# A change to a kernel

A Trainium2 kernel in raw Bass. Each change is traced through the code before it is run; then its result is given, and at the end why.

## The inputs

From the reference program:

~~~python
kernel_name = 'mk_perceiver_d1_seqx_r4_b6d09a'
~~~

The reference program's inputs, by name, type and shape:

~~~text
x: float32 [1, 128, 512]
ctx_2048: float32 [1, 12544, 512]
L0_xattn_Wq: float32 [512, 2048]
L0_xattn_Wk: float32 [512, 2048]
L0_xattn_Wv: float32 [512, 2048]
L0_xattn_Wo: float32 [2048, 512]
L0_attn_log_decay: float32 [16]
L0_attn_Wq: float32 [512, 512]
L0_attn_Wk: float32 [512, 512]
L0_attn_Wv: float32 [512, 512]
L0_attn_Wo: float32 [512, 512]
L0_attn_Wg1: float32 [512, 32]
L0_attn_Wg2: float32 [32, 512]
L0_attn_norm_w: float32 [512]
L0_ffn_w1: float32 [2048, 512]
L0_ffn_b1: float32 [2048]
L0_ffn_ln_g: float32 [2048]
L0_ffn_ln_b: float32 [2048]
L0_ffn_w2: float32 [512, 2048]
L0_ffn_b2: float32 [512]
~~~

## The kernel

This version passes the check below. Parts that the changes do not touch are left out, as marked.

~~~python
from contextlib import ExitStack
import concourse.bass as bass
from concourse import mybir
P = 128
D = 512
KC = D // P
H = 16
HD = 128
SKV = 12544
CT = 2
CW = CT * P
NCH = SKV // CW
CHW = KC * CW + CT * D
PW = CHW // H
QW = 4 * PW
F = 2048
AH = 16
AHD = D // AH
WP = 16
EPS = 1e-5
# ... lines 21 to 23 left out
BLK = 2 * P
# ... lines 25 to 30 left out
MAGIC = 1.5 * 2.0 ** 23
# ... lines 32 to 37 left out
AX = mybir.AxisListType
# ... lines 39 to 47 left out
STEPS = make_steps()
NS = len(STEPS)
def user(c, last):
    of = [k for k, (_, a, w) in enumerate(STEPS) if a <= c < a + w]
    return of[-1] if last else of[0]
# ... lines 53 to 59 left out
def window(k):
    _, a, w = STEPS[k]
# ... lines 62 to 67 left out
def block_in(k, slot):
    _, a, w = STEPS[k]
    return next(c for c in range(a, a + w) if ring_slot(c) == slot)
def perceiver_layer(nc, x_d, ctx_d, qk_d, vo_d, aw_d, wg1_d, wg2_d, w12_d, ld_d, normw_d, b1_d,
                    lng_d, lnb_d, b2_d, ident_d, diff_d, mask_d, out_d):
    es = ExitStack()
    with es:
# ... lines 75 to 78 left out
        def sem(name):
            return es.enter_context(nc.semaphore(name))
# ... lines 81 to 94 left out
        wter = sb("wter", 2 * D, BF16)
        ident = sb("ident", P)
        identb = sb("identb", P, BF16)
        ld = sb("ld", AH)
# ... lines 99 to 103 left out
        rl = sb("rl", 2)
        wabs = sb("wabs", 2 * WP)
        wsc = sb("wsc", 8)
        st = sb("st", 64)
        mhalf = sb("mhalf", AH)
# ... lines 109 to 113 left out
        tern = bulk[:, 0:WP * D].bitcast(BF16)
        b1b, lngb = (bulk[:, WP * D + n * F:WP * D + (n + 1) * F] for n in range(2))
        ring_vo = bulk[:, VO:VO + NVO * SL]
        aw_q, lnbb = (pt[:, n * 2 * F:(n + 1) * 2 * F].bitcast(F32) for n in range(2))
        b2b, nwb = wst[:, 0:D], wst[:, D:2 * D]
        aw_k, aw_v, aw_o = (nring[:, n * KC * D:(n + 1) * KC * D] for n in range(3))
        xin, x1 = (nring[:, 3 * KC * D + n * D:3 * KC * D + (n + 1) * D] for n in range(2))
# ... lines 121 to 125 left out
        ms = late[:, 8 * P:8 * P + 4 * AH]
        x2 = prob[:, 5 * D:6 * D]
# ... lines 128 to 142 left out
        def slot(k, n=1):
            return acc[:, k * D:(k + n) * D]
        def h_rows_t(n):
            return prob[:, n * D // 2:(n + 1) * D // 2].bitcast(BF16)
# ... lines 147 to 149 left out
            if n == 1:
                return bulk16[:, at:at + P]
            return bulk16[:, at:at + n * stride * SLOT].rearrange("p (n s) -> p n s", s=stride * SLOT)[:, :, 0:P]
        def t_part(c, lo):
            at = ring_slot(c) * SLOT + lo * 7 * BLK
            return bulk16[:, at:at + 7 * BLK]
        def whole_slot(ring, c):
            return ring[:, ring_slot(c) * SLOT:(ring_slot(c) + 1) * SLOT]
        def q_part(e, lo, blk=0, n=1):
            at = 2 * TRW + ((e * 2 + lo) * 7 + blk) * BLK
            return bulk16[:, at:at + n * BLK]
        def n_part(c, lo, blk):
            at = ring_slot(c) * SLOT + (lo * 7 + blk) * BLK
            return nring16[:, at:at + BLK]
        ps_s = pb("ps_s", 1024)
        ps_t = pb("ps_t", 1024)
        ps_v = pb("ps_v", 1024)
        ps_w = pb("ps_w", 1024)
        ps_u, ps_a = ps_v[:, 0:D], ps_v[:, D:2 * D]
        ps_b, ps_c = ps_w[:, 0:D], ps_w[:, D:2 * D]
        val_a, val_e = ps_v[:, D - BLK:D], ps_v[:, D:D + BLK]
# ... lines 171 to 176 stand in the diff
            return ps_s[:, D:D + cols(k)]
        def bank_e(k):
            return ps_s[:, D - cols(k):D]
        def bank_b(k):
            return ps_t[:, D - cols(k):D]
        def bank_d(k):
            return ps_t[:, D:D + cols(k)]
        def row_of(g):
            return (ps_w, ps_v)[g][:, D - BLK:D + BLK]
        def heads_of(k):
            return 2 * STEPS[k][0], 2 * STEPS[k][0] + 1
        def visit(k):
            return sum(e == STEPS[k][0] for e, _, _ in STEPS[:k])
        def alphas(k):
            return sum(visit(i) > 0 for i in range(k + 1))
        def vo_slot(f):
            return ring_vo[:, (f % NVO) * SL:(f % NVO + 1) * SL]
        def last_step(e):
            return max(k for k, step in enumerate(STEPS) if step[0] == e)
        Q_ORDER = [h for k in range(NP) for h in heads_of(k)]
        ABS_AT, QUANT_AT = 10, 50
        in_x = sem("in_x")
        in_const = sem("in_const")
        in_qk = [sem(f"in_qk{k}") for k in range(4)]
        in_vo = [sem(f"in_vo{k}") for k in range(NVO)]
        in_ctx = sem("in_ctx")
        in_nt = [sem(f"in_nt{g}") for g in range(2)]
        in_pt = [sem(f"in_pt{g}") for g in range(2)]
        in_w = [sem(f"in_w{k}") for k in range(2)]
        out_w = [sem(f"out_w{k}") for k in range(2)]
        in_tern = sem("in_tern")
        in_aw = sem("in_aw")
        in_aw2 = [sem(f"in_aw2{n}") for n in range(3)]
        in_bc = sem("in_bc")
        half_set = sem("half_set")
# ... lines 212 to 217 stand in the diff
        q_mm = sem("q_mm")
        q_cp = sem("q_cp")
        qk_mm = sem("qk_mm")
        q_even = sem("q_even")
        q_odd = sem("q_odd")
        q_sum = sem("q_sum")
        q_hi = sem("q_hi")
        q_lo = sem("q_lo")
        seeded = sem("seeded")
        t_sum = sem("t_sum")
        ctx_hi = sem("ctx_hi")
        ctx_lo = sem("ctx_lo")
        s1_done = sem("s1_done")
        s5_done = sem("s5_done")
        s6_done = sem("s6_done")
        s7_done = sem("s7_done")
        s3_done = sem("s3_done")
        s2_done = sem("s2_done")
        s4_done = sem("s4_done")
        a_copied = sem("a_copied")
        e_copied = sem("e_copied")
# ... lines 239 to 270 left out
        dec_m = sem("dec_m")
        rl_done = sem("rl_done")
        un_done = sem("un_done")
        ut_mm = sem("ut_mm")
        ut_cp = sem("ut_cp")
        o_mm = sem("o_mm")
        o_cp = sem("o_cp")
        out_mm = sem("out_mm")
        x2_done = sem("x2_done")
        p_mm = sem("p_mm")
        a_exp = sem("a_exp")
        a_silu = sem("a_silu")
        g1_cp = sem("g1_cp")
        sc_mm = sem("sc_mm")
        sc_dec = sem("sc_dec")
        ao_mm = sem("ao_mm")
        an_done = sem("an_done")
        at_mm = sem("at_mm")
        at_cp = sem("at_cp")
        ap_mm = sem("ap_mm")
        f_q = sem("f_q")
# ... lines 292 to 298 stand in the diff
        h_norm = sem("h_norm")
# ... lines 300 to 306 stand in the diff
        block = es.enter_context(nc.Block())
        def prep_at(k):
            return next((c for c in range(NCH) if SPLIT_AT[c] == k), None)
        def turned(engine, c):
            engine.wait_ge(in_nt[c % 2], 16 * (c // 2 + 1))
        def p_at(k, g, lo=0, blk=0):
            return (8 * WIN * P if g else 0) + (lo * (4, 3)[g] + blk) * cols(k)
        def pt_at(k):
            return (k % 2) * 2 * 7 * WIN * P
        def pp_part(k, lo, blk, n=1):
            at = p_at(k, blk // GROUP, lo, blk % GROUP)
            return pp[:, at:at + n * cols(k)]
        def prob_part(k, blk, n=1):
            return prob[:, (blk + 1) * cols(k):(blk + 1 + n) * cols(k)]
        def prob_of(k, g):
            return prob_part(k, (V21, V12)[g], 2)
        def scores_of(k, g):
            n = cols(k)
            return (ps_s, ps_t)[g][:, D - n:D + n]
        def nmax_of(k, g, before=0):
            at = (visit(k) - before) % 2 * H + heads_of(k)[g]
# ... lines 328 to 334 left out
        def _(sp):
# ... lines 336 to 359 left out
            sp.dma_start(ident[:, :], ident_d).then_inc(in_x, 16)
# ... lines 361 to 372 left out
            def store_w(n):
                sp.wait_ge(w_quant, n + 1)
                sp.dma_start(tern_d[n], wter[:, (n % 2) * D:(n % 2 + 1) * D]).then_inc(out_w[n % 2], 16)
# ... lines 376 to 412 left out
            sp.dma_start(ld[:, :], ld_d.rearrange("(o n) -> o n", o=1).to_broadcast([P, AH])).then_inc(in_const, 16)
            sp.dma_start(wg1[:, :], wg1_d).then_inc(in_const, 16)
            sp.dma_start(wg2[0:AHD, :], wg2_d).then_inc(in_const, 16)
# ... lines 416 to 426 left out
            for n in range(2):
                sp.wait_ge(out_w[n], 16 * WP)
                sp.dma_start(tern[:, n * WP * D:(n + 1) * WP * D].rearrange("p (n d) -> p n d", d=D),
                             tern_d[n * WP:(n + 1) * WP].rearrange("n p d -> p n d")).then_inc(in_tern, 16)
            for dst, src, n in ((nwb, normw_d, D), (b1b, b1_d, F), (lngb, lng_d, F), (lnbb, lnb_d, F), (b2b, b2_d, D)):
                sp.dma_start(dst, src.rearrange("(o n) -> o n", o=1).to_broadcast([P, n])).then_inc(in_bc, 16)
# ... lines 433 to 436 left out
        def _(pool):
            nc.gpsimd.memset(mhalf[:, :], -0.5).then_inc(half_set, 1)
            pool.wait_ge(half_set, 1)
            def rsqrt_guess(n, out, var, w):
                pool.wait_ge(lnx, n)
                nc.gpsimd.tensor_tensor(out, var, mhalf[:, 0:w], ALU.pow).then_inc(lna, 1)
            rsqrt_guess(1, st[:, 9:10], st[:, 8:9], 1)
# ... lines 444 to 446 left out
            def sum_t(j, at=None):
# ... lines 448 to 450 left out
                for dst, a, b in ((T1, B12, B11), (T2, B22, T1), (T3, B22, B12), (T4, B21, T2)):
                    nc.gpsimd.tensor_tensor(piece(stage, dst), piece(stage, a), piece(stage, b),
                                            ALU.subtract).then_inc(t_sum, 1)
                    sums_t[0] += 1
                    pool.wait_ge(t_sum, sums_t[0])
            totals = [0]
            def sums(k):
                if not visit(k):
                    return
                pool.wait_ge(al_done, alphas(k))
                h = heads_of(k)[0]
                total = lsum[:, h:h + 2]
                for b, op in ((alpha, ALU.mult), (rsum, ALU.add)):
                    nc.gpsimd.tensor_tensor(total, total, b[:, h:h + 2], op).then_inc(l_done, 1)
                    totals[0] += 1
                    pool.wait_ge(l_done, totals[0])
            sum_t(0)
            for k in range(NS):
                found = prep_at(k + 1)
                if k:
                    sums(k - 1)
                if found is not None:
                    sum_t(found, k)
                if k == ABS_AT + 2 * WP + 1:
                    pool.wait_ge(w_sum, 1)
# ... lines 476 to 485 stand in the diff
            nc.scalar.activation(xt[:, :], ps_s[:, 0:D], ACT.Copy).then_inc(ytc, 1)
            def q_copy(ii):
                act.wait_ge(q_mm, ii + 1)
                if ii:
                    act.wait_ge(qk_mm, 2 * ii)
                nc.scalar.activation(qt[:, :], ps_c[:, BLK:2 * BLK], ACT.Copy).then_inc(q_cp, 1)
            def q_out(ii):
                act.wait_ge(qk_mm, 2 * ii + 1)
                if ii >= 2:
                    act.wait_ge(q_lo, ii)
                nc.scalar.activation(q_piece(2 * ii), ps_u[:, :], ACT.Copy, scale=Q_SCALE).then_inc(q_even, 1)
            def q_hi_part(ii):
                act.wait_ge(q_sum, 4 * (ii + 1))
                nc.scalar.activation(q_part(STEPS[ii][0], 0, 0, 7), q_blocks(ii), ACT.Copy).then_inc(q_hi, 1)
            def split_hi(k):
                c = prep_at(k)
                if c is None:
                    return
                act.wait_ge(t_sum, 4 * (c + 1))
                if c >= RING:
                    turned(act, c - RING)
                nc.scalar.activation(t_part(c, 0), stage[:, 0:7 * BLK], ACT.Copy, scale=CTX_SCALE).then_inc(ctx_hi, 1)
            def exp_head(k, g):
# ... lines 509 to 516 left out
                nc.scalar.activation(prob_of(k, g), scores_of(k, g), ACT.Exp, bias=nmax_of(k, g), scale=EXP_SCALE,
                                     accum_out=total).then_inc(exp_done[g], 1)
            def hi_part(k, blk, n, sums):
# ... lines 520 to 525 left out
                nc.scalar.activation(pp_part(k, 0, blk, n), prob_part(k, blk, n), ACT.Copy, scale=P_SCALE).then_inc(hi_done, 1)
            def value_a(k):
# ... lines 528 to 530 left out
                nc.scalar.activation(val_b, val_a, ACT.Copy).then_inc(va_copied, 1)
            def value_e_u(k):
                act.wait_ge(v5_done, k + 1)
                act.wait_ge(d_done, min(k + 1 + LAG, NS))
                nc.scalar.activation(part_e[:, 0:BLK], val_e, ACT.Copy).then_inc(ve_copied, 1)
# ... lines 536 to 538 left out
                nc.scalar.activation(part_v[:, :], val_b, ACT.Copy).then_inc(vu_copied, 1)
            def step(k):
                ii = k + 2
                act.wait_ge(s1_done, k + 1)
                nc.scalar.activation(bank_b(k), bank_a(k), ACT.Copy).then_inc(a_copied, 1)
# ... lines 544 to 546 left out
                nc.scalar.activation(part_e[:, 0:cols(k)], bank_e(k), ACT.Copy).then_inc(e_copied, 1)
                act.wait_ge(s6_done, k + 1)
                nc.scalar.activation(part_u[:, 0:cols(k)], bank_b(k), ACT.Copy).then_inc(u_copied, 1)
# ... lines 550 to 573 left out
                if visit(k):
                    for g, h in enumerate(heads_of(k)):
                        last = nc.scalar.activation(alpha[:, h:h + 1], nmax_of(k, g, 1), ACT.Exp, bias=nmax_of(k, g), scale=-1.0)
                    last.then_inc(al_done, 1)
# ... lines 578 to 586 left out
                step(k)
            for f in range(H):
                act.wait_ge(ut_mm, f + 1)
                if f >= 2:
                    act.wait_ge(o_mm, f - 1)
                nc.scalar.activation(ut[:, (f % 2) * D:(f % 2 + 1) * D], ps_s[:, (f % 2) * D:(f % 2 + 1) * D],
                                     ACT.Copy).then_inc(ut_cp, 1)
                if f in (2, 3):
                    value_a(NS - 4 + f)
                    value_e_u(NS - 4 + f)
                if f == 8:
                    act.wait_ge(dec_p, 4)
                    nc.scalar.activation(decay[:, :], decay[:, :], ACT.Exp).then_inc(dec_e, 1)
            act.wait_ge(ytp, 2)
            nc.scalar.activation(slot(1), ps_t[:, 0:D], ACT.Copy).then_inc(ytc, 1)
            act.wait_ge(p_mm, 1)
            nc.scalar.activation(g1t[0:AHD, :], ps_a[0:AHD, 0:P], ACT.Copy).then_inc(g1_cp, 1)
            for n, src in enumerate((ps_s[:, 0:D], ps_s[:, D:2 * D])):
                act.wait_ge(p_mm, n + 2)
                nc.scalar.activation(slot(3 + 2 * n), src, ACT.Silu).then_inc(a_silu, 1)
            act.wait_ge(p_mm, 4)
# ... lines 608 to 614 stand in the diff
            nc.scalar.activation(x2[:, :], ps_c[:, :], ACT.Copy).then_inc(x2_done, 1)
# ... lines 616 to 637 stand in the diff
            def link(ins):
                chain[0] += 1
                ins.then_inc(dve, 1)
# ... lines 641 to 651 stand in the diff
                link(nc.vector.tensor_tensor(r, r, tmp, ALU.mult))
            def layer_norm(src, dst):
                link(nc.vector.bn_stats(st[:, 0:6], src))
                link(nc.vector.bn_aggr(st[:, 6:8], st[:, 0:6]))
                nc.vector.tensor_scalar(st[:, 8:9], st[:, 7:8], EPS, None, ALU.add).then_inc(lnx, 1)
                refine(st[:, 9:10], st[:, 8:9], st[:, 10:11])
                nc.vector.tensor_scalar(dst, src, st[:, 6:7], st[:, 9:10], ALU.subtract, ALU.mult).then_inc(ydone, 1)
            v.wait_ge(in_x, 32)
            link(nc.vector.tensor_copy(identb[:, :], ident[:, :]))
            layer_norm(xin0, y0)
            def q_out(ii):
                v.wait_ge(qk_mm, 2 * ii + 2)
                if ii >= 2:
                    v.wait_ge(q_lo, ii)
                nc.vector.tensor_scalar(q_piece(2 * ii + 1), ps_a[:, :], Q_SCALE, None, ALU.mult).then_inc(q_odd, 1)
            def q_four_sums(ii):
                v.wait_ge(q_even, ii + 1)
                v.wait_ge(q_odd, ii + 1)
                a21, a22, a11, a12, s1, s2, s3, s4 = (q32(ii)[:, n * BLK:(n + 1) * BLK]
                                                      for n in (0, 1 + A22, 1 + A11, 1 + A12, 1 + S1, 1 + S2, 1 + S3, 1 + S4))
                nc.vector.tensor_tensor(s1, a21, a22, ALU.add).then_inc(q_sum, 1)
                nc.vector.tensor_tensor(s3, a11, a21, ALU.subtract).then_inc(q_sum, 1)
                v.wait_ge(q_sum, 4 * ii + 1)
                nc.vector.tensor_tensor(s2, s1, a11, ALU.subtract).then_inc(q_sum, 1)
                v.wait_ge(q_sum, 4 * ii + 3)
                nc.vector.tensor_tensor(s4, a12, s2, ALU.subtract).then_inc(q_sum, 1)
            def q_lo_part(ii):
                v.wait_ge(q_hi, ii + 1)
                nc.vector.tensor_tensor(q_part(STEPS[ii][0], 1, 0, 7), q_blocks(ii), q_part(STEPS[ii][0], 0, 0, 7),
                                        ALU.subtract).then_inc(q_lo, 1)
            PIECES = ((0, 3), (3, 2), (5, 2))
            def split_lo(k, n):
# ... lines 684 to 688 left out
                nc.vector.scalar_tensor_tensor(t_part(c, 1)[:, at:at + m], stage[:, at:at + m], CTX_SCALE,
                                               t_part(c, 0)[:, at:at + m], ALU.mult, ALU.subtract).then_inc(ctx_lo, 1)
            maxima = [0]
            def add_and_max(k, g):
                dst, a, b, done = ((bank_e(k), bank_e(k), part_u, e_done), (bank_d(k), bank_b(k), part_e, d_done))[g]
                if g == 0:
                    v.wait_ge(mx_done, maxima[0])
                nc.vector.tensor_tensor_reduce(dst, a, b[:, 0:cols(k)], 1.0, (mx[:, 0:1], LOWEST)[g], ALU.add, ALU.max,
                                               accum_out=mx[:, 2 + g:3 + g]).then_inc(done, 1)
            def max_head(k, g):
                nc.vector.reduce_max(mx[:, g:g + 1], (bank_a, bank_b)[g](k), AX.X).then_inc(mx_done, 1)
                maxima[0] += 1
            def nm_head(k, g):
                v.wait_ge((e_done, d_done)[g], k + 1)
                if g:
                    v.wait_ge(mx_done, maxima[0])
                    link(nc.vector.tensor_tensor(mx[:, 3:4], mx[:, 1:2], mx[:, 3:4], ALU.max))
                whole = mx[:, 2 + g:3 + g]
                if visit(k):
                    nc.vector.scalar_tensor_tensor(nmax_of(k, g), whole, -EXP_SCALE, nmax_of(k, g, 1), ALU.mult,
                                                   ALU.min).then_inc(nm_done[g], 1)
                else:
                    nc.vector.tensor_scalar(nmax_of(k, g), whole, -EXP_SCALE, None, ALU.mult).then_inc(nm_done[g], 1)
            def prob_sum(k, n):
                dst, a, b, op = ((S1, V21, V22, ALU.add), (S3, V21, V11, ALU.subtract),
                                 (S2, S1, V11, ALU.subtract), (S4, S2, V12, ALU.subtract))[n]
# ... lines 715 to 724 left out
                nc.vector.tensor_tensor(prob_part(k, dst), prob_part(k, a), prob_part(k, b), op).then_inc(p_sum, 1)
            def lo_part(k, blk, n, place):
                v.wait_ge(hi_done, 5 * k + place)
                nc.vector.scalar_tensor_tensor(pp_part(k, 1, blk, n), prob_part(k, blk, n), P_SCALE, pp_part(k, 0, blk, n),
                                               ALU.mult, ALU.subtract).then_inc(lo_done, 1)
            def add_values(k, g):
# ... lines 731 to 734 left out
                if visit(k):
                    nc.vector.scalar_tensor_tensor(acc_of(h), acc_of(h), alpha[:, h:h + 1], row_of(g), ALU.mult,
                                                   ALU.add).then_inc(acc_done[g], 1)
                else:
                    nc.vector.tensor_copy(acc_of(h), row_of(g)).then_inc(acc_done[g], 1)
            def value_sum_d(k):
# ... lines 741 to 744 left out
                nc.vector.tensor_tensor(val_d, val_b, part_e[:, 0:BLK], ALU.subtract).then_inc(vd_done, 1)
            def value_sum_e(k):
                v.wait_ge(v3_done, k + 1)
                v.wait_ge(vu_copied, k + 1)
                nc.vector.tensor_tensor(val_e, part_v[:, :], val_e, ALU.subtract).then_inc(ve_done, 1)
            def quant(k, m):
# ... lines 751 to 754 left out
                if m == 0:
                    v.wait_ge(in_w[n % 2], 16 * (WP + n // 2 + 1))
                    nc.vector.tensor_scalar(piece, piece, wsc[:, 4 + n // WP:5 + n // WP], MAGIC, ALU.mult, ALU.add).then_inc(w_step, 1)
                elif m == 1:
                    v.wait_ge(w_step, 2 * n + 1)
                    nc.vector.tensor_scalar(piece, piece, -MAGIC, 1.0, ALU.add, ALU.min).then_inc(w_step, 1)
                else:
# ... lines 762 to 764 left out
                    nc.vector.tensor_scalar(wter[:, (n % 2) * D:(n % 2 + 1) * D], piece, -1.0, None, ALU.max).then_inc(w_quant, 1)
            def step(k):
# ... lines 767 to 787 left out
                if k == ABS_AT + 2 * WP + 1:
                    v.wait_ge(w_abs, 2 * WP)
                    nc.vector.tensor_reduce(wsc[:, 0:2], wabs[:, :].rearrange("p (m n) -> p m n", m=2), AX.X,
                                            ALU.add).then_inc(w_sum, 1)
                if k == QUANT_AT - 1:
                    v.wait_ge(w_all, 1)
                    link(nc.vector.tensor_scalar(wsc[:, 6:8], wsc[:, 2:4], 1.0 / (F * D), 1e-5, ALU.mult, ALU.max))
                    link(nc.vector.reciprocal(wsc[:, 4:6], wsc[:, 6:8]))
# ... lines 796 to 825 left out
            def norm_head(f):
# ... lines 827 to 831 left out
                nc.vector.reciprocal(rl[:, f % 2:f % 2 + 1], lsum[:, h:h + 1]).then_inc(rl_done, 1)
# ... lines 833 to 835 left out
                nc.vector.tensor_scalar(un[:, (f % 2) * D:(f % 2 + 1) * D], acc_of(h), rl[:, f % 2:f % 2 + 1],
                                        1.0 / (P_SCALE * CTX_SCALE), ALU.mult, ALU.mult).then_inc(un_done, 1)
            def o_copy(f):
# ... lines 839 to 841 left out
                nc.vector.tensor_copy(ot[:, (f % 3) * P:(f % 3 + 1) * P], ps_t[:, (f % 2) * D:(f % 2) * D + P]).then_inc(o_cp, 1)
# ... lines 843 to 850 left out
            for f in range(H):
# ... lines 852 to 856 left out
                    value_sum_d(k)
                    value_sum_e(k)
                    add_values(k, 1)
                    add_values(k, 0)
                if 4 <= f < 8:
                    v.wait_ge(in_const, 16 * 5)
                    nc.vector.tensor_tensor(dec3[:, f - 4], diff3, ld3[:, f - 4].to_broadcast([P, 4, P]), ALU.mult).then_inc(dec_p, 1)
                elif 10 <= f < 14:
                    v.wait_ge(dec_e, 1)
                    nc.vector.tensor_tensor(dec3[:, f - 10], dec3[:, f - 10], mask3, ALU.mult).then_inc(dec_m, 1)
            v.wait_ge(out_mm, H)
            v.wait_ge(in_xr, 16)
            link(nc.vector.tensor_tensor(x1[:, :], ps_u[:, :], xin[:, :], ALU.add))
            layer_norm(x1[:, :], slot(0))
            v.wait_ge(dec_m, 4)
            for j in range(4):
                v.wait_ge(sc_mm, j + 1)
                src = (ps_s[:, 0:D], ps_s[:, D:2 * D], ps_t[:, 0:D], ps_t[:, D:2 * D])[j]
                nc.vector.tensor_tensor(slot(8 + j), src, decay[:, j * D:(j + 1) * D], ALU.mult).then_inc(sc_dec, 1)
            v.wait_ge(a_exp, 1)
            v.wait_ge(ao_mm, 1)
# ... lines 878 to 884 stand in the diff
            nc.vector.tensor_tensor(slot(14).rearrange("p (h e) -> p h e", h=AH),
# ... lines 886 to 938 stand in the diff
            h_stats(2)
            h_stats(3)
            link(nc.vector.bn_aggr(st[:, 6:8], st[:, 24:48]))
            nc.vector.tensor_scalar(st[:, 8:9], st[:, 7:8], EPS, None, ALU.add).then_inc(lnx, 1)
            for n in range(4):
                last = nc.vector.scalar_tensor_tensor(slot(n), slot(4 + n), st[:, 6:7], lngb[:, n * D:(n + 1) * D],
                                                      ALU.subtract, ALU.mult)
            link(last)
            refine(st[:, 9:10], st[:, 8:9], st[:, 10:11])
            for n in range(4):
                nc.vector.scalar_tensor_tensor(slot(n), slot(n), st[:, 9:10], lnbb[:, n * D:(n + 1) * D], ALU.mult,
                                               ALU.add).then_inc(h_norm, 1)
            v.wait_ge(h_norm, 2)
            nc.vector.tensor_reduce(st[:, 48:49], slot(0, 2), AX.X, ALU.max, apply_absolute_value=True)
            v.wait_ge(h_sq, 4)
            link(nc.vector.tensor_reduce(st[:, 16:17], st[:, 20:24], AX.X, ALU.add))
            nc.vector.tensor_scalar(st[:, 12:13], st[:, 16:17], 1.0 / F, EPS, ALU.mult, ALU.add).then_inc(lnx, 1)
# ... lines 956 to 966 stand in the diff
        @block.tensor
        def _(pe):
            mm = nc.tensor.matmul
            def transposes(dst, src, n, idn):
                for k in range(n):
                    last = nc.tensor.transpose(dst[:, k * P:(k + 1) * P], src[:, k * P:(k + 1) * P], idn[:, :])
                return last
            pe.wait_ge(dve, 1)
            for bank in (ps_t[:, 0:D], ps_b):
                for c in range(KC):
                    mm(bank[:, c * P:(c + 1) * P], identb[:, :], identb[:, :], start=(c == 0), stop=(c == KC - 1), skip_group_check=True)
            pe.wait_ge(ydone, 1)
            transposes(ps_s, y0, KC, ident).then_inc(ytp, 1)
            pe.wait_ge(ytc, 1)
            def q_heads(ii):
                if ii >= 5:
                    pe.wait_ge(acc_done[0], ii - 4)
                for i in (2 * ii, 2 * ii + 1):
                    w = qk_slot(i)
                    pe.wait_ge(in_qk[qk_place(i)[0]], 16 * qk_place(i)[1])
                    for c in range(KC):
                        last = mm(ps_c[:, BLK + (i % 2) * HD:BLK + (i % 2 + 1) * HD], w[:, c * HD:(c + 1) * HD], xt[:, c * P:(c + 1) * P],
                                  start=(c == 0), stop=(c == KC - 1), skip_group_check=True)
                last.then_inc(q_mm, 1)
            def q_prime(i):
# ... lines 992 to 997 left out
                for c in range(KC):
                    last = mm((ps_u, ps_a)[i % 2][:, c * P:(c + 1) * P], w[:, D + c * P:D + (c + 1) * P],
                              qt[:, (i % 2) * HD:(i % 2 + 1) * HD], start=True, stop=True)
                last.then_inc(qk_mm, 1)
            def product(k, dst, a, b, first, last):
                e = STEPS[k][0]
                for c in range(2):
                    for qlo, tlo in ((0, 0), (0, 1), (1, 0)):
                        at = 0
                        for run in window(k)[1]:
                            n = run[2]
                            out = dst[:, at:at + n * P]
                            ins = mm(out if n == 1 else out.rearrange("p (n m) -> p n m", m=P),
                                     q_part(e, qlo, a)[:, c * P:(c + 1) * P], t_moving(k, run, tlo, b, c),
                                     start=(first and c == 0 and qlo == 0 and tlo == 0 and at == 0),
                                     stop=(last and c == 1 and qlo == 1 and at + n * P == cols(k)), skip_group_check=True)
                            at += n * P
                return ins
            def value_product(k, dst, a, b, first, last):
                w = STEPS[k][2]
                g = a // GROUP
                for n, slot in enumerate(window(k)[0]):
                    c = block_in(k, slot)
                    for plo, clo in ((0, 0), (0, 1), (1, 0)):
                        tile = pt_at(k) + p_at(k, g, plo, a % GROUP) + n * P
                        ins = mm(dst, pt[:, tile:tile + P], n_part(c, clo, b), start=(first and n == 0 and plo == 0 and clo == 0),
                                 stop=(last and n == w - 1 and plo == 1), skip_group_check=True)
                return ins
            def values(k):
                _, lowest, w = STEPS[k]
# ... lines 1028 to 1054 left out
            def step(k):
                _, a, w = STEPS[k]
# ... lines 1057 to 1089 left out
            def turn(f):
# ... lines 1091 to 1094 left out
                transposes(ps_s[:, (f % 2) * D:(f % 2 + 1) * D], un[:, (f % 2) * D:(f % 2 + 1) * D], KC, ident).then_inc(ut_mm, 1)
            def finish(f):
# ... lines 1097 to 1102 left out
                for c in range(KC):
                    half = (c + 2) % KC
                    last = mm(ps_t[:, (f % 2) * D:(f % 2) * D + HD], w[:, half * HD:(half + 1) * HD],
                              ut[:, (f % 2) * D + c * P:(f % 2) * D + (c + 1) * P], start=(c == 0), stop=(c == KC - 1))
                last.then_inc(o_mm, 1)
            def add_out(f):
                w = vo_slot(f)
                pe.wait_ge(o_cp, f + 1)
                mm(ps_u[:, :], ot[:, (f % 3) * P:(f % 3 + 1) * P], w[:, D:2 * D], start=(f == 0), stop=(f == H - 1),
                   skip_group_check=True).then_inc(out_mm, 1)
            turn(0)
            turn(1)
            finish(0)
            for f in range(1, H):
                if f + 1 < H:
                    turn(f + 1)
                finish(f)
                if f in (1, 2):
                    values(NS - 3 + f)
                if f == 3:
                    pe.wait_ge(acc_done[1], NS)
                    pe.wait_ge(acc_done[0], NS)
                    add_out(0)
                if f == 4:
                    add_out(1)
                if f >= 4:
# ... lines 1129 to 1138 stand in the diff
            yt = slot(1)
            for c in range(KC):
                last = mm(ps_a[0:AHD, 0:P], wg1[:, c * AHD:(c + 1) * AHD], yt[:, c * P:(c + 1) * P], start=(c == 0),
                          stop=(c == KC - 1))
            last.then_inc(p_mm, 1)
            for n, (w, s) in enumerate(((aw_q, in_aw), (aw_k, in_aw2[0]))):
                pe.wait_ge(s, 16)
                for e in range(KC):
                    for c in range(KC):
                        last = mm(ps_s[:, n * D + e * P:n * D + (e + 1) * P], w[:, c * D + e * P:c * D + (e + 1) * P],
                                  yt[:, c * P:(c + 1) * P], start=(c == 0), stop=(c == KC - 1))
                last.then_inc(p_mm, 1)
            pe.wait_ge(g1_cp, 1)
            mm(ps_b[:, :], g1t[0:AHD, :], wg2[0:AHD, :], start=True, stop=True).then_inc(p_mm, 1)
            pe.wait_ge(in_aw2[1], 16)
            for c in range(KC):
                last = mm(ps_a[:, :], yt[:, c * P:(c + 1) * P], aw_v[:, c * D:(c + 1) * D], start=(c == 0),
# ... lines 1156 to 1168 stand in the diff
                for e in range(4):
                    h = 4 * e + j
                    last = mm(ps_u[:, h * AHD:(h + 1) * AHD], slot(8 + j)[:, e * P:(e + 1) * P],
# ... lines 1172 to 1180 stand in the diff
                last = mm(ps_c[:, :], slot(1)[:, c * P:(c + 1) * P], aw_o[:, c * D:(c + 1) * D], start=False,
# ... lines 1182 to 1211 stand in the diff
            last.then_inc(f2_mm, 1)
def kernel(x, ctx_2048, L0_xattn_Wq, L0_xattn_Wk, L0_xattn_Wv, L0_xattn_Wo, L0_attn_log_decay, L0_attn_Wq,
           L0_attn_Wk, L0_attn_Wv, L0_attn_Wo, L0_attn_Wg1, L0_attn_Wg2, L0_attn_norm_w, L0_ffn_w1, L0_ffn_b1,
           L0_ffn_ln_g, L0_ffn_ln_b, L0_ffn_w2, L0_ffn_b2):
    import numpy as np
    import concourse.bacc as bacc
    from concourse.bass_utils import run_bass_kernel_spmd
    def rows(w):
        n, m = w.shape[0] // P, w.shape[1]
        return w.reshape(n, P, m).transpose(1, 0, 2).reshape(P, n * m)
    ctx = np.asarray(ctx_2048).reshape(NCH, CT, P, D)
    ctx_t = ctx.reshape(NCH, CW, KC, P).transpose(0, 3, 2, 1).reshape(NCH, P, KC * CW)
    ctx_n = ctx.transpose(0, 2, 1, 3).reshape(NCH, P, CT * D)
    packed = np.concatenate([ctx_t, ctx_n], axis=2).reshape(NCH, P, 4, QW).transpose(0, 2, 1, 3)
    def heads(w):
        return np.asarray(w).reshape(KC, P, H, HD).transpose(2, 1, 0, 3).reshape(H, P, KC * HD)
    wk_t = np.asarray(L0_xattn_Wk).T.reshape(H, HD, D)
    wo = np.asarray(L0_xattn_Wo).reshape(H, HD, D)
    s, t = np.arange(P)[:, None], np.arange(P)[None, :]
    w1 = rows(np.asarray(L0_ffn_w1).T).reshape(P, WP, D).transpose(1, 0, 2)
    w2 = np.asarray(L0_ffn_w2).T.reshape(WP, P, D)
    arrays = {
# ... lines 1234 to 1247 left out
        "ident": np.eye(P, dtype=np.float32),
# ... lines 1249 to 1261 left out
~~~

## The check

Each version is built for the chip and then run in the instruction-level simulator with its race detector on. The run must end, and the outputs must be finite and agree with the reference within bounds. A version can fail by a data race, a semaphore race, a deadlock, NaN or inf, wrong values, a read of memory that it has not written, or a refusal by the build. The simulator fills memory that was never written with NaN and refuses most reads of bytes that still belong to an earlier tile.

## Change 1, to the kernel above

~~~diff
--- before.py
+++ after.py
@@ -171,6 +171,10 @@
         val_b, val_d = ps_w[:, D - BLK:D], ps_w[:, D:D + BLK]
         def h_turned(n):
             return (ps_t, ps_s)[n // 2][:, (n % 2) * D:(n % 2) * D + D // 2].bitcast(BF16)
+        def h_bank(n):
+            return (ps_s, ps_t)[n // 2][:, (n % 2) * D:(n % 2 + 1) * D]
+        def h_bits(n):
+            return slot(12 + n // 2)[:, (n % 2) * D // 2:(n % 2 + 1) * D // 2].bitcast(BF16)
         def cols(k):
             return STEPS[k][2] * P
         def bank_a(k):
@@ -212,6 +216,10 @@
         dve = sem("dve")
         lnx = sem("lnx")
         lna = sem("lna")
+        ms_inv = sem("ms_inv")
+        ms_root = sem("ms_root")
+        h_seed = sem("h_seed")
+        f2_b = sem("f2_b")
         ydone = sem("ydone")
         ytp = sem("ytp")
         ytc = sem("ytc")
@@ -292,7 +300,6 @@
         f_tp = sem("f_tp")
         f_tc = sem("f_tc")
         h_mm = sem("h_mm")
-        h_done = sem("h_done")
         h_exp = sem("h_exp")
         h_silu = sem("h_silu")
         h_gelu = sem("h_gelu")
@@ -300,7 +307,7 @@
         h_sq = sem("h_sq")
         f2_q = sem("f2_q")
         f2_tp = sem("f2_tp")
-        f2_tc = sem("f2_tc")
+        f2_tc = [sem(f"f2_tc{g}") for g in range(2)]
         f2_mm = sem("f2_mm")
         res = sem("res")
         stored = sem("stored")
@@ -476,10 +483,9 @@
                     nc.gpsimd.partition_all_reduce(wsc[:, 2:4], wsc[:, 0:2], P, bass.bass_isa.ReduceOp.add).then_inc(w_all, 1)
             sums(NS - 1)
             rsqrt_guess(2, st[:, 9:10], st[:, 8:9], 1)
-            rsqrt_guess(3, ms[:, 2 * AH:3 * AH], ms[:, AH:2 * AH], AH)
-            for n in range(4, 8):
-                k = 9 if n % 2 == 0 else 13
-                rsqrt_guess(n, st[:, k:k + 1], st[:, k - 1:k], 1)
+            rsqrt_guess(3, st[:, 9:10], st[:, 8:9], 1)
+            rsqrt_guess(4, st[:, 9:10], st[:, 8:9], 1)
+            rsqrt_guess(5, st[:, 13:14], st[:, 12:13], 1)
         @block.scalar
         def _(act):
             act.wait_ge(ytp, 1)
@@ -608,7 +614,10 @@
             nc.scalar.activation(slot(12), ps_b[:, :], ACT.Tanh, scale=0.5).then_inc(a_exp, 1)
             act.wait_ge(p_mm, 5)
             nc.scalar.activation(slot(7), ps_a[:, :], ACT.Silu).then_inc(a_silu, 1)
-            nc.scalar.activation(rl[0:1, 0:1], mhalf[0:1, 0:1], ACT.Gelu)
+            nc.scalar.activation(rl[0:1, 0:1], ident[0:1, 0:1], ACT.Sqrt)
+            act.wait_ge(ms_inv, 1)
+            nc.scalar.activation(ms[:, 2 * AH:3 * AH], ms[:, 3 * AH:4 * AH], ACT.Sqrt).then_inc(ms_root, 1)
+            nc.scalar.activation(rl[0:1, 1:2], mhalf[0:1, 0:1], ACT.Gelu)
             act.wait_ge(at_mm, 1)
             nc.scalar.activation(slot(1), ps_t[:, 0:D], ACT.Copy).then_inc(at_cp, 1)
             act.wait_ge(ap_mm, 1)
@@ -616,22 +625,28 @@
             act.wait_ge(f_tp, 1)
             nc.scalar.activation(prob[:, :].bitcast(BF16)[:, 0:D], ps_a[:, 0:D // 2].bitcast(BF16), ACT.Copy).then_inc(f_tc, 1)
             def h_tanh(n):
-                act.wait_ge(h_done, n + 1)
-                nc.scalar.activation(slot(8 + n), slot(n), ACT.Tanh, scale=0.5).then_inc(h_exp, 1)
+                act.wait_ge(h_mm, n + 1)
+                act.wait_ge(h_seed, 4)
+                nc.scalar.activation(slot(8 + n), h_bank(n), ACT.Tanh, scale=st[:, 50:51]).then_inc(h_exp, 1)
             h_tanh(0)
             h_tanh(1)
             for n in range(4):
                 act.wait_ge(h_silu, n + 1)
-                nc.scalar.activation(slot(4 + n), slot(8 + n), ACT.Gelu, scale=0.5).then_inc(h_gelu, 1)
+                nc.scalar.activation(slot(4 + n), slot(8 + n), ACT.Gelu, scale=st[:, 50:51]).then_inc(h_gelu, 1)
                 if n < 2:
                     h_tanh(n + 2)
             for n in range(4):
                 act.wait_ge(h_norm, n + 1)
                 nc.scalar.activation(slot(8 + n), slot(n), ACT.Square, accum_out=st[:, 20 + n:21 + n]).then_inc(h_sq, 1)
-            for n in range(4):
+            def h_round(n):
+                act.wait_ge(f2_q, n + 1)
+                nc.scalar.activation(h_bits(n), slot(n), ACT.Copy, bias=-MAGIC).then_inc(f2_b, 1)
+            h_round(0)
+            h_round(1)
+            for n in range(2):
                 act.wait_ge(f2_tp, n + 1)
-                nc.scalar.activation(h_rows_t(n), h_turned(n),
-                                     ACT.Copy).then_inc(f2_tc, 1)
+                nc.scalar.activation(h_rows_t(n), h_turned(n), ACT.Copy).then_inc(f2_tc[0], 1)
+                h_round(n + 2)
         @block.vector
         def _(v):
             chain = [0]
@@ -641,11 +656,12 @@
                 v.wait_ge(dve, chain[0])
             guesses = [0]
             def refine(r, var, tmp):
-                guesses[0] += 1
-                v.wait_ge(lna, guesses[0])
                 if var.shape[1] == 1:
+                    guesses[0] += 1
+                    v.wait_ge(lna, guesses[0])
                     link(nc.vector.scalar_tensor_tensor(tmp, r, var, r, ALU.mult, ALU.mult))
                 else:
+                    v.wait_ge(ms_root, 1)
                     link(nc.vector.tensor_tensor(tmp, r, r, ALU.mult))
                     link(nc.vector.tensor_tensor(tmp, tmp, var, ALU.mult))
                 link(nc.vector.tensor_scalar(tmp, tmp, -0.5, 1.5, ALU.mult, ALU.add))
@@ -878,7 +894,8 @@
             link(nc.vector.scalar_tensor_tensor(slot(13), slot(12), 1.0, ps_u[:, :], ALU.add, ALU.mult))
             link(nc.vector.tensor_tensor(slot(14), slot(13), slot(13), ALU.mult))
             link(nc.vector.tensor_reduce(ms[:, 0:AH], slot(14).rearrange("p (h e) -> p h e", h=AH), AX.X, ALU.add))
-            nc.vector.tensor_scalar(ms[:, AH:2 * AH], ms[:, 0:AH], 0.25 / AHD, EPS, ALU.mult, ALU.add).then_inc(lnx, 1)
+            link(nc.vector.tensor_scalar(ms[:, AH:2 * AH], ms[:, 0:AH], 0.25 / AHD, EPS, ALU.mult, ALU.add))
+            nc.vector.reciprocal(ms[:, 3 * AH:4 * AH], ms[:, AH:2 * AH]).then_inc(ms_inv, 1)
             v.wait_ge(in_bc, 16 * 5)
             nc.vector.scalar_tensor_tensor(slot(13), slot(13), 0.5, nwb, ALU.mult, ALU.mult)
             refine(ms[:, 2 * AH:3 * AH], ms[:, AH:2 * AH], ms[:, 0:AH])
@@ -886,53 +903,44 @@
                                     slot(13).rearrange("p (h e) -> p h e", h=AH),
                                     ms[:, 2 * AH:3 * AH].rearrange("p (h o) -> p h o", o=1).to_broadcast([P, AH, AHD]),
                                     ALU.mult).then_inc(an_done, 1)
-            v.wait_ge(x2_done, 1)
-            def row_factors(w, both):
-                refine(st[:, 13:14], st[:, 12:13], st[:, 10:11])
-                if both:
-                    link(nc.vector.tensor_tensor(st[:, 14:15], st[:, 9:10], st[:, 13:14], ALU.mult))
-                f = st[:, 14:15] if both else st[:, 13:14]
+            def row_factors(f):
                 link(nc.vector.tensor_scalar(st[:, 17:18], st[:, 17:18], f, 1e-5, ALU.mult, ALU.max))
                 link(nc.vector.reciprocal(st[:, 18:19], st[:, 17:18]))
                 link(nc.vector.tensor_scalar(st[:, 18:19], st[:, 18:19], 127.0, f, ALU.mult, ALU.mult))
-            def to_8_bits(y, dst, ready):
+            def to_8_bits(y):
                 link(nc.vector.tensor_scalar(y, y, st[:, 18:19], MAGIC, ALU.mult, ALU.add))
-                link(nc.vector.tensor_scalar(y, y, MAGIC + 127.0, MAGIC - 128.0, ALU.min, ALU.max))
-                nc.vector.tensor_scalar(dst, y, -MAGIC, None, ALU.add).then_inc(ready, 1)
+                return nc.vector.tensor_scalar(y, y, MAGIC + 127.0, MAGIC - 128.0, ALU.min, ALU.max)
             def back_factor(w):
                 link(nc.vector.tensor_scalar(st[:, 19:20], st[:, 17:18], 1.0 / 127.0, wsc[:, 6 + w:7 + w], ALU.mult,
                                              ALU.mult))
             y = slot(0)
-            link(nc.vector.bn_stats(st[:, 0:6], x2[:, :]))
+            v.wait_ge(ap_mm, 1)
+            link(nc.vector.bn_stats(st[:, 0:6], ps_c[:, :]))
             link(nc.vector.bn_aggr(st[:, 6:8], st[:, 0:6]))
-            nc.vector.tensor_scalar(st[:, 8:9], st[:, 7:8], EPS, None, ALU.add).then_inc(lnx, 1)
+            nc.vector.tensor_scalar(st[:, 8:9], st[:, 7:8], 1.0 + EPS, EPS * EPS, ALU.mult, ALU.add).then_inc(lnx, 1)
+            v.wait_ge(x2_done, 1)
             link(nc.vector.tensor_scalar(y, x2[:, :], st[:, 6:7], None, ALU.subtract))
+            link(nc.vector.tensor_reduce(st[:, 17:18], y, AX.X, ALU.max, apply_absolute_value=True))
             refine(st[:, 9:10], st[:, 8:9], st[:, 10:11])
-            link(nc.vector.scalar_tensor_tensor(st[:, 12:13], st[:, 9:10], st[:, 7:8], st[:, 9:10], ALU.mult, ALU.mult))
-            nc.vector.tensor_scalar(st[:, 12:13], st[:, 12:13], EPS, None, ALU.add).then_inc(lnx, 1)
-            link(nc.vector.tensor_reduce(st[:, 17:18], y, AX.X, ALU.max, apply_absolute_value=True))
-            row_factors(0, True)
-            to_8_bits(y, slot(2)[:, 0:D // 2].bitcast(BF16), f_q)
+            row_factors(st[:, 9:10])
+            link(to_8_bits(y))
+            nc.vector.tensor_scalar(slot(2)[:, 0:D // 2].bitcast(BF16), y, -MAGIC, None, ALU.add).then_inc(f_q, 1)
             back_factor(0)
-            def h_in(n):
-                v.wait_ge(h_mm, n + 1)
-                src = (ps_s[:, 0:D], ps_s[:, D:2 * D], ps_t[:, 0:D], ps_t[:, D:2 * D])[n]
-                nc.vector.scalar_tensor_tensor(slot(n), src, st[:, 19:20], b1b[:, n * D:(n + 1) * D], ALU.mult,
-                                               ALU.add).then_inc(h_done, 1)
+            link(nc.vector.reciprocal(st[:, 51:52], st[:, 19:20]))
+            link(nc.vector.tensor_scalar(st[:, 50:51], st[:, 19:20], 0.5, None, ALU.mult))
+            v.wait_ge(f_tp, 1)
+            for n in range(4):
+                nc.vector.tensor_scalar(h_bank(n), b1b[:, n * D:(n + 1) * D], st[:, 51:52], None, ALU.mult).then_inc(h_seed, 1)
             def h_silu_of(n):
                 v.wait_ge(h_exp, n + 1)
-                nc.vector.scalar_tensor_tensor(slot(8 + n), slot(8 + n), 1.0, slot(n), ALU.add,
+                nc.vector.scalar_tensor_tensor(slot(8 + n), slot(8 + n), 1.0, h_bank(n), ALU.add,
                                                ALU.mult).then_inc(h_silu, 1)
             def h_stats(n):
                 v.wait_ge(h_gelu, n + 1)
                 link(nc.vector.bn_stats(st[:, 24 + 6 * n:30 + 6 * n], slot(4 + n)))
-            h_in(0)
-            h_in(1)
             h_silu_of(0)
-            h_in(2)
             h_silu_of(1)
             h_stats(0)
-            h_in(3)
             h_silu_of(2)
             h_stats(1)
             h_silu_of(3)
@@ -956,11 +964,15 @@
             v.wait_ge(h_norm, 4)
             link(nc.vector.tensor_reduce(st[:, 49:50], slot(2, 2), AX.X, ALU.max, apply_absolute_value=True))
             link(nc.vector.tensor_tensor(st[:, 17:18], st[:, 48:49], st[:, 49:50], ALU.max))
-            row_factors(1, False)
+            refine(st[:, 13:14], st[:, 12:13], st[:, 10:11])
+            row_factors(st[:, 13:14])
             for n in range(4):
-                to_8_bits(slot(n), slot(12 + n // 2)[:, (n % 2) * D // 2:(n % 2 + 1) * D // 2].bitcast(BF16), f2_q)
+                to_8_bits(slot(n)).then_inc(f2_q, 1)
             back_factor(1)
             link(nc.vector.tensor_tensor(slot(14), x2[:, :], b2b, ALU.add))
+            for n in (2, 3):
+                v.wait_ge(f2_tp, n + 1)
+                nc.vector.tensor_copy(h_rows_t(n), h_turned(n)).then_inc(f2_tc[1], 1)
             v.wait_ge(f2_mm, 1)
             nc.vector.scalar_tensor_tensor(slot(15), ps_c[:, :], st[:, 19:20], slot(14), ALU.mult,
                                            ALU.add).then_inc(res, 1)
@@ -1129,10 +1141,10 @@
                     add_out(f - 2)
             add_out(H - 2)
             add_out(H - 1)
-            def keep_warm(n):
-                for _ in range(n):
-                    mm(ps_s[:, 0:D], identb[:, :], wter[:, 0:D], start=True, stop=True)
-            keep_warm(14)
+            def keep_warm(n, *banks):
+                for i in range(n):
+                    mm(banks[i % len(banks)], identb[:, :], wter[:, 0:D], start=True, stop=True)
+            keep_warm(14, ps_s[:, 0:D])
             pe.wait_ge(ydone, 2)
             transposes(ps_t, acc, KC, ident).then_inc(ytp, 1)
             pe.wait_ge(ytc, 2)
@@ -1156,13 +1168,13 @@
                           stop=(c == KC - 1))
             last.then_inc(p_mm, 1)
             pe.wait_ge(a_silu, 2)
-            for j in range(4):
-                dst = (ps_s, ps_s, ps_t, ps_t)[j]
-                for e in range(4):
-                    last = mm(dst[:, (j % 2) * D + e * P:(j % 2) * D + (e + 1) * P],
+            for e in range(4):
+                for j in range(4):
+                    last = mm(h_bank(j)[:, e * P:(e + 1) * P],
                               slot(5)[AHD * j:AHD * (j + 1), e * P:(e + 1) * P],
                               slot(3)[AHD * j:AHD * (j + 1), e * P:(e + 1) * P], start=True, stop=True)
-                last.then_inc(sc_mm, 1)
+                    if e == 3:
+                        last.then_inc(sc_mm, 1)
             pe.wait_ge(a_silu, 3)
             for j in range(4):
                 pe.wait_ge(sc_dec, j + 1)
@@ -1172,9 +1184,10 @@
                               slot(7)[:, h * AHD:(h + 1) * AHD], start=True, stop=True)
             last.then_inc(ao_mm, 1)
             mm(ps_c[:, :], ident[:, :], x1[:, :], start=True, stop=False)
-            keep_warm(16)
+            keep_warm(16, ps_s[:, 0:D])
             pe.wait_ge(an_done, 1)
             transposes(ps_t, slot(14), KC, ident).then_inc(at_mm, 1)
+            keep_warm(2, ps_s[:, 0:D])
             pe.wait_ge(at_cp, 1)
             pe.wait_ge(in_aw2[2], 16)
             for c in range(KC):
@@ -1182,30 +1195,30 @@
                           stop=(c == KC - 1))
             last.then_inc(ap_mm, 1)
             def second(n):
-                pe.wait_ge(f2_tc, n + 1)
+                pe.wait_ge(f2_tc[n // 2], n % 2 + 1)
                 for k in range(4):
                     c = 4 * n + k
                     last = mm(ps_c[:, :], h_rows_t(n)[:, k * P:(k + 1) * P], tern[:, WP * D + c * D:WP * D + (c + 1) * D],
                               start=(c == 0), stop=(c == WP - 1), skip_group_check=True)
                 return last
-            keep_warm(28)
+            keep_warm(20, h_bank(0), h_bank(1), h_bank(2), h_bank(3))
             pe.wait_ge(f_q, 1)
             transposes(ps_a[:, 0:D // 2].bitcast(BF16), slot(2)[:, 0:D // 2].bitcast(BF16), KC, identb).then_inc(f_tp, 1)
+            keep_warm(2, ps_b)
             pe.wait_ge(f_tc, 1)
             pe.wait_ge(in_tern, 32)
             rows_t = prob[:, :].bitcast(BF16)
             for n in range(4):
+                pe.wait_ge(h_seed, n + 1)
                 for c in range(KC):
-                    dst = (ps_s, ps_s, ps_t, ps_t)[n]
-                    last = mm(dst[:, (n % 2) * D:(n % 2 + 1) * D], rows_t[:, c * P:(c + 1) * P],
-                              tern[:, c * F + n * D:c * F + (n + 1) * D], start=(c == 0), stop=(c == KC - 1))
+                    last = mm(h_bank(n), rows_t[:, c * P:(c + 1) * P], tern[:, c * F + n * D:c * F + (n + 1) * D],
+                              start=False, stop=(c == KC - 1), skip_group_check=True)
                 last.then_inc(h_mm, 1)
             pe.wait_ge(h_norm, 1)
-            keep_warm(24)
+            keep_warm(24, ps_s[:, 0:D])
             for n in range(4):
-                pe.wait_ge(f2_q, n + 1)
-                src = slot(12 + n // 2)[:, (n % 2) * D // 2:(n % 2 + 1) * D // 2].bitcast(BF16)
-                transposes(h_turned(n), src, 4, identb).then_inc(f2_tp, 1)
+                pe.wait_ge(f2_b, n + 1)
+                transposes(h_turned(n), h_bits(n), 4, identb).then_inc(f2_tp, 1)
                 if n:
                     second(n - 1)
             last = second(3)
~~~

### Trace

1. The diff in order.
   - Helpers `h_bank` (ps_s/ps_t halves) and `h_bits` (slots 12 and 13 as BF16) are added.
   - Semaphores `ms_inv`, `ms_root`, `h_seed`, `f2_b` are added. `h_done` goes, and `f2_tc` becomes a pair.
   - Pool: seven rsqrt guesses become five.
   - ACT: Sqrt for the ms root, tanh straight from PSUM with scale `st[:, 50:51]`, `h_round`, and two turned copies instead of four.
   - DVE: `refine` has two wait forms, `reciprocal` into `ms[:, 3*AH:4*AH]`, and bn_stats reads `ps_c`. It also has a one-step variance, PSUM seeds and two turned copies.
   - PE: `keep_warm` takes banks, the score loop is reordered, and the h matmuls use `start=False`.

2. Do the guesses still pair? `lnx` rises at layer_norm (1, 2), FFN st[8] (3), hidden norm st[8] (4) and st[12] (5). Pool's calls wait 1..5 with outputs st[9], st[9], st[9], st[9], st[13]. `refine` counts only when `var.shape[1] == 1`, giving lna 1..5 at the same places. The ms call waits `ms_root` instead. The last `refine(st[:, 13:14], ...)` waits lna 5. The counts agree.

3. Is the single variance the same function? Formerly f = 1/sqrt((v+e)(v/(v+e)+e)) = 1/sqrt(v + e·v + e²). The new st[8] is v(1+EPS)+EPS². They are identical. `row_factors(st[:, 9:10])` uses that root, and st[17] is the linked maximum of |y|, reduced before it is scaled.

4. The ms root. DVE links ms[AH:2AH], then the reciprocal increments `ms_inv`. ACT waits 1 and writes Sqrt into ms[2AH:3AH], then `ms_root`. `ms` is 4*AH wide, so the fourth group fits. DVE waits `ms_root` before reading r. ACT reaches its wait after p_mm 5 and a_silu. DVE gets to the reciprocal after `ao_mm`, whose matmuls need a_silu 3, issued by ACT before the wait. No cycle arises. The dummy outputs rl[0,0] and rl[0,1] were last read in norm_head, which precedes `out_mm`, hence ytp and this point.

5. The reordered scores. For e=0, j=0..3 write `h_bank(0..3)[:, 0:128]`, and e=3 writes columns 384:512. Row tile j always writes bank j, so different row tiles never share a bank. Each output is a lone start=True product. `sc_mm` increments at e=3 for j=0,1,2,3, giving 1..4. DVE's read of bank j comes after bank j's last product, while PE is on other banks.

6. Will the matmuls with `start=False` add onto the seeds? `keep_warm(20, ...)` sends i=0..19 over banks 0..3, five each, 512 columns and 128 partitions, start=True. As the Trainium skill's PSUM page states, a matmul sets the bits on its columns, while a VectorE write neither sets nor clears them. After those, PE writes `ps_a` (transposes) and `ps_b` (two warmers), not these banks. The bits of all four are set, so c=0 adds onto the seed and c=1..3 continue. The condition holds without relying on initial bits.

7. Are seeds ordered against the warmers? DVE waits `f_tp` 1, which rides on a transpose issued after all 20. The TensorE page says matmuls complete in program order, so the warmers are finished. PE waits h_seed n+1: 1 for bank 0, 3 for bank 2, 4 for bank 3. DVE writing bank 1 beside PE in bank 0 is a different bank. The seeds are fp32 writes to PSUM, legal for VectorE. Earlier readers of ps_t (at_cp) and ps_s (sc_dec) are awaited before the warmers.

8. Scaling. Let s = st[19]. Bank = b1/s + raw = h/s. Tanh gets 0.5·s·bank = h/2. `(tanh+1)*bank` is 2·silu(h)/s, and Gelu's scale 0.5·s restores silu(h). st[50] and st[51] are linked before the seeds and lie within st's 64 columns. ACT waits `h_seed` 4, so st[50] is visible. The later `back_factor(1)` rewrites only st[19]. Values match the former path.

9. The h readers. ACT tanh(1) reads bank 1 while DVE silu(0) reads bank 0. Silu(n) waits h_exp n+1, so no two engines hold the same bank. Slot(n) no longer holds h; its next use is the normalisation write from slot(4+n), so nothing reads the missing value. With `h_in` gone, its `h_mm` wait is replaced by ACT's wait and, through `h_exp`, by DVE's.

10. The 8-bit tail. DVE's clamp increments f2_q 1..4. ACT rounds 0 and 1, copies turned 0, rounds 2, copies turned 1, rounds 3. PE: f2_b 1 → transpose 0; f2_b 2 → transpose 1, second(0) on f2_tc[0]≥1; f2_b 3 → transpose 2, second(1) on f2_tc[0]≥2; f2_b 4 → transpose 3, second(2) on f2_tc[1]≥1, then second(3) on ≥2. DVE copies at f2_tp 3 and 4. Round 3 needs only copy 1, which needs f2_tp 2, so no loop closes. `slot(n)-MAGIC` is exact in fp32 and at most 8 bits, hence exact in BF16. The immediate bias on ScalarE is a legal operand form.

11. Buffers of the tail. h_bits(0..3) fill slots 12 and 13; slot 14 holds the residual. h_rows_t(2) and (3) cover prob columns 512:1024, while x2 is 2560:3072. Transposes 0 and 1 write ps_t's two banks, 2 and 3 ps_s's, so DVE's copy of turned 2 is in a different bank from transpose 3. ps_s warmers end before transpose 2 on the same queue.

12. `keep_warm(2, ps_b)` writes ps_w's low bank. Its last reader, Tanh into slot(12), precedes a_exp and so `an_done`, which PE waited. `ps_c` is the other bank. The two ps_s warmers after the at transposes leave ps_t alone.

13. The bn_stats on `ps_c`. DVE has `v.wait_ge(ap_mm, 1)` and ACT has `act.wait_ge(ap_mm, 1)` before Copy of `ps_c` into x2. Does anything order them? No: both may read one bank at once, and `x2_done` is awaited only afterwards. The PSUM page says even two readers of one bank and quadrant raise a collision on silicon. No write is involved, so as a memory race the pair is harmless, and both return the same accumulated product. Whether the simulator's check counts two reads as a conflict is not decided by the printed lines. PE's next write to ps_c is second(0), after h_norm, which depends on both reads.

14. Weighing. Counts, banks, numerics and waits close. The riskiest new dependence is the seeded accumulation, closed by `keep_warm(20, h_bank(0), ...)` together with `v.wait_ge(f_tp, 1)`. The remaining risk is the unordered pair of reads of `ps_c`, which would appear as a bank conflict if reads against reads are flagged. With no write in that pair, the forecast is that the version passes.

Verdict before the run: it passes the check (chance of passing: 77 in 100).

### Result

The version failed with a data race.

~~~text
PsumBankConflict: PSUM bank conflict (core 0): Activation READ(ps_w) and the earlier DVE READ(ps_w) both use PSUM bank 7, partitions 0-31, and nothing orders them: the earlier instruction is DVE instruction #3374 and engine Activation is only synchronized with DVE instructions through #3373.
Prior Instruction I-17588 : DVE BNStats wait:S[ap_mm]>=1 out=[dt.float32@st_set:[[64, 128], [1, 6]]] in=[dt.float32@ps_w_set+512:[[1024, 128], [1, 512]]]  update:S[dve]++1
Current Instruction I-10152 : ACT Activation wait:S[ap_mm]>=1 out=[dt.float32@prob_set+2560:[[3072, 128], [1, 512]]] in=[dt.float32@ps_w_set+512:[[1024, 128], [1, 512]], 0, 1, 0] func=ActivationFunctionType.Copy  update:S[x2_done]++1
~~~

## Trying a fix

Step 13 found this pair: DVE #3374 is `bn_stats` on `ps_c`, I-10152 the Copy into `x2`, both in bank 7 behind `ap_mm` alone. Reads do conflict. Making ACT wait for `lnx` 3 orders them and keeps the statistics ahead of the copy.

~~~diff
--- before.py
+++ after.py
@@ -622,4 +622,5 @@
             nc.scalar.activation(slot(1), ps_t[:, 0:D], ACT.Copy).then_inc(at_cp, 1)
             act.wait_ge(ap_mm, 1)
+            act.wait_ge(lnx, 3)
             nc.scalar.activation(x2[:, :], ps_c[:, :], ACT.Copy).then_inc(x2_done, 1)
             act.wait_ge(f_tp, 1)
~~~

The third `lnx` increment follows the linked `bn_stats` and `bn_aggr`, so the DVE read has ended before ACT's Copy. DVE waits `x2_done` only after that increment, so no cycle forms, and the fourth and fifth increments are ordered after ACT's wait. No count changes. The remaining risk is a later conflict or bound failure that this stop hid; the seeds, warmers and tail copies close on recount. Chance of passing: 85 in 100.

The patched version passed the check.

The pass confirms that `act.wait_ge(lnx, 3)` orders the two reads and brings in no deadlock or semaphore race; the patched version was not run on a chip. It cures the fault and keeps the statistics on `ps_c`. ACT's Copy also waits for `bn_aggr` and the write of `st[:, 8:9]`, slightly more order than the bank needs, so it can overlap neither.

## Why change 1 failed

The rule that decides the case is in the Trainium skill's page on PSUM: two engines may not access one bank and quadrant at once, reads against reads included. By that page a chip that overlaps them reports `PSUM_COLLISION` (status 1004), and the readers mostly get wrong data. That overlap was not run here.

The kernel before the change was protected by `v.wait_ge(x2_done, 1)`, which stood before its statistics, and these read `x2` in SBUF.

The trace in hindsight. Step 13 went wrong. It asked what orders the two waits on `ap_mm`, answered "No", and even cited the rule that two readers collide on silicon. It then wrote "as a memory race the pair is harmless, and both return the same accumulated product". That assumed that only a pair containing a write matters. It contradicts the page it had just cited, by which colliding readers mostly get wrong data.

It also left open whether the check counts two reads. The check's description lists a data race and does not settle that, but the PSUM page's rule was reason to treat the pair as a fault. The two identical waits, with `v.wait_ge(x2_done, 1)` standing after `bn_stats`, showed the fault before the run. Step 14 carried the error into the verdict by dismissing the pair because it had no write.

With the one wait added, the patched version passed, so no second fault that the check detects lay behind this one.

To carry over. When a change moves an engine's read from an SBUF copy to the PSUM source, look for a semaphore that orders it against every other engine's access to that bank and quadrant, reads included. Two engines waiting on the same matmul semaphore are not ordered with each other by those waits alone.
